# A change to a kernel

A Trainium2 kernel in raw Bass. Each change is traced through the code before it is run; then its result is given, and at the end why.

## The inputs

From the reference program:

~~~python
kernel_name = 'mk_cond_seq_d1_seqx_r4_1f72d1'
~~~

The reference program's inputs, by name, type and shape:

~~~text
x: float32 [16, 256, 288]
cond_1152: float32 [16, 288]
L0_cond_w_mod: float32 [288, 1728]
L0_cond_b_mod: float32 [1728]
L0_cond_w_qkv: float32 [288, 864]
L0_cond_b_qkv: float32 [864]
L0_cond_g_q: float32 [18]
L0_cond_g_k: float32 [18]
L0_cond_w_proj: float32 [288, 288]
L0_cond_b_proj: float32 [288]
L0_cond_w1: float32 [288, 1152]
L0_cond_b1: float32 [1152]
L0_cond_w2: float32 [1152, 288]
L0_cond_b2: float32 [288]
~~~

## The kernel

This version passes the check below. Parts that the changes do not touch are left out, as marked.

~~~python
import concourse.bass as bass
from concourse import mybir
from contextlib import ExitStack
F32 = mybir.dt.float32
F32R = mybir.dt.float32r
F16 = mybir.dt.float16
I32 = mybir.dt.int32
ALU = mybir.AluOpType
ACT = mybir.ActivationFunctionType
AX = mybir.AxisListType
BATCH, TOK, HID = 16, 256, 288
NH, HD, MLP = 16, 18, 1152
P = 128
TT = TOK // P
REST = HID - 2 * P
MT = MLP // P
QUADS = NH // 4
GROUPS = 2 * QUADS
MAXIMA = 2 * GROUPS
HALF = (3 * HID) // 2
VH = HID // 2
SLOT = 64
MROW = 3 * HD
# ... lines 24 to 28 left out
def cond_block_kernel(nc, x, cond, w_mod, b_mod, w_qkv, b_qkv, g_q, g_k, w_proj, b_proj, w1, b1, w2, b2, out):
    ctx = ExitStack()
    with ctx:
        def sb(name, shape, dt=F32):
            return ctx.enter_context(nc.sbuf_tensor(name, shape, dt))
# ... lines 34 to 36 left out
        bias_dram = nc.dram_tensor("bias_scratch", [BATCH, 2, 3 * HID], F32).ap()
        wq_hi = sb("wq_hi", [P, 2, 2, HALF], F32R)
        wq_lo = sb("wq_lo", [P, 2, 2, HALF], F32R)
        wq_c = sb("wq_c", [P, 2, HALF], F32R)
        wp_hi = sb("wp_hi", [P, 2, HID], F32R)
        wp_lo = sb("wp_lo", [P, 2, HID], F32R)
        wp_c = sb("wp_c", [P, HID], F32R)
        w1_hi = sb("w1_hi", [P, 2, MLP], F32R)
        w1_lo = sb("w1_lo", [P, 2, MLP], F32R)
        w1_c = sb("w1_c", [P, MLP], F32R)
        w2_hi = sb("w2_hi", [P, MT, HID], F32R)
        w2_lo = sb("w2_lo", [P, MT, HID], F32R)
        w2_raw = sb("w2_raw", [P, MT, HID])
        w2_b = sb("w2_b", [2, HID], F32R)
        ones2 = sb("ones2", [2, P], F32R)
        ident = sb("ident", [P, P])
        ident16 = sb("ident16", [P, P], F16)
        neg_half = sb("neg_half", [P, TT])
        gain = sb("gain", [P, HD])
        score_scale = sb("score_scale", [P, 1])
        columns = sb("columns", [P, BATCH, 6 + MT])
        sc1 = sb("sc1", [P, 3])
        sc2 = sb("sc2", [P, 3])
        bias2 = sb("bias2", [P, MT])
        b1_cols = sb("b1_cols", [P, MT])
        sh_hi = sb("sh_hi", [P, 2, BATCH], F32R)
        sh_lo = sb("sh_lo", [P, 2, BATCH], F32R)
        sh_c = sb("sh_c", [CB, BATCH], F32R)
        gate1 = sb("gate1", [P, HID])
        gate2 = sb("gate2", [P, HID])
        x_a = sb("x_a", [P, TT, HID])
        waited = sb("waited", [P, 1])
        warm = sb("warm", [1, 1])
        unused = sb("unused", [1, 1])
        xt_c = sb("xt_c", [P, TOK], F32R)
        stack = sb("stack", [P, TT, 2, NH, SLOT], F16)
        v = sb("v", [P, TT, NH, 32])
# ... lines 74 to 79 left out
        (x_a_in, bias_rows_in, sc1_in, x_b_in, gate1_in, sc2_in, gate2_in, bias2_in, x1_moved, out_stored,
         max_rows_in) = [sem(n) for n in (
             "x_a_in", "bias_rows_in", "sc1_in", "x_b_in", "gate1_in", "sc2_in", "gate2_in", "bias2_in",
             "x1_moved", "out_stored", "max_rows_in")]
        (ln1_stats, ln1_var, ln1_eps, ln1_rstd, xhat_ready, x_turned, xt_hi_kept, xt_lo_kept, qkv_done, squared,
         raw_kept, ssq_ready, newton, factor_ready, qk_normed, qk_hi_kept, qk_lo_kept, qk_turned, qk_kept,
         max_scores, max_done, max_split, max_turned, max_kept,
         v_spread) = [sem(n) for n in (
             "ln1_stats", "ln1_var", "ln1_eps", "ln1_rstd", "xhat_ready", "x_turned", "xt_hi_kept", "xt_lo_kept",
             "qkv_done", "squared", "raw_kept", "ssq_ready", "newton", "factor_ready", "qk_normed", "qk_hi_kept",
             "qk_lo_kept", "qk_turned", "qk_kept", "max_scores", "max_done", "max_split", "max_turned", "max_kept",
             "v_spread")]
        (scores_done, exps_done, pv_done, oT_kept, o_back, recip_ready, o_normed, o_turned, ot_hi_kept, ot_lo_kept,
         projected, gated1_ready, x1_ready, ln2_stats, ln2_var, ln2_eps, ln2_rstd, xhat2_ready, ln2_turned,
         lt_hi_kept, lt_lo_kept) = [sem(n) for n in (
             "scores_done", "exps_done", "pv_done", "oT_kept", "o_back", "recip_ready", "o_normed", "o_turned",
             "ot_hi_kept", "ot_lo_kept", "projected", "gated1_ready", "x1_ready", "ln2_stats", "ln2_var", "ln2_eps",
             "ln2_rstd", "xhat2_ready", "ln2_turned", "lt_hi_kept", "lt_lo_kept")]
# ... lines 98 to 104 left out
        with ExitStack() as prep:
# ... lines 106 to 116 left out
            gqk = tmp("gqk", [P, 2, HD])
            gprod = tmp("gprod", [P, HD])
            gmax = tmp("gmax", [P, 3])
            head_mean = tmp("head_mean", [P, 3, 2 * NH])
            bq_row = tmp("bq_row", [1, 3 * HID])
            bq_mean = tmp("bq_mean", [1, 2 * NH])
# ... lines 123 to 129 left out
            bias_parts_hi = tmp("bias_parts_hi", [BATCH, 2, HALF], F32R)
            bias_parts_lo = tmp("bias_parts_lo", [BATCH, 2, HALF], F32R)
            w1_rawc = tmp("w1_rawc", [CB, MLP])
            wp_raw = tmp("wp_raw", [P, 3, HID])
            (c_loaded, wm_in_0, wm_in_1, wm_in_2, wq_in, w1_in, wp_in, g_in, bq_in, small_in, id_set, set_up, silu_e, silu,
             cT_turned, cT_kept, mod_done, mod_kept, sh_turned, shT_kept, centred, brow_done, brow_kept,
             w1_hi_done, wp_hi_done, split_lo, rows_hi, rows_lo, rows_in, gains, rest_kept, pool_lo_done,
             wq_hi_done, ones_set, sh_split) = [tsem(n) for n in (
                 "c_loaded", "wm_in_0", "wm_in_1", "wm_in_2", "wq_in", "w1_in", "wp_in", "g_in", "bq_in", "small_in",
                 "id_set", "set_up", "silu_e", "silu", "cT_turned", "cT_kept", "mod_done", "mod_kept",
# ... lines 140 to 144 left out
            with nc.Block() as block:
                @block.sync
                def _(sp):
                    def two_tiles(w):
                        return w[0:2 * P].rearrange("(k p) n -> p k n", p=P)
                    def last_rows(w):
                        return w[None, 2 * P:HID].broadcast_to([3, REST, w.shape[1]])
# ... lines 152 to 203 left out
                    act.activation(w1_hi[:, 1, :], w1_raw[:, 1, :], ACT.Copy).then_inc(w1_hi_done, 1)
                    act.activation(w1_c[0:CB, :], w1_rawc[:, :], ACT.Copy).then_inc(w1_hi_done, 1)
                    keep_mod(3)
                    act.wait_ge(wp_in, 32)
                    act.activation(wp_hi[:, :, :], wp_raw[:, 0:2, :], ACT.Copy).then_inc(wp_hi_done, 1)
                    act.activation(wp_c[0:CB, :], wp_raw[0:CB, 2, :], ACT.Copy).then_inc(wp_hi_done, 1)
                    keep_mod(4)
                    keep_mod(5)
                @block.gpsimd
                def _(pool):
                    pool.memset(ident[:, :], 0.0).then_inc(id_set, 1)
                    pool.memset(ident16[:, :], 0.0).then_inc(id_set, 1)
                    pool.wait_ge(id_set, 2)
                    for n, m in enumerate((ident, ident16)):
                        pool.affine_select(out=m[:, :], in_=m[:, :], compare_op=ALU.not_equal, fill=1.0, base=0,
                                           pattern=[[-1, P]], channel_multiplier=1).then_inc(id_set, 1)
                    pool.memset(neg_half[:, :], -0.5).then_inc(set_up, 1)
                    pool.memset(v[:, :, :, HD:HD + 1], 1.0).then_inc(set_up, 1)
                    pool.memset(v[:, :, :, HD + 1:32], 0.0).then_inc(set_up, 1)
                    pool.memset(stack[:, :, 0, :, MROW:SLOT], 0.0).then_inc(set_up, 1)
                    pool.memset(stack[:, :, 1, :, MROW:MROW + 2], 1.0).then_inc(set_up, 1)
                    pool.memset(stack[:, :, 1, :, MROW + 2:SLOT], 0.0).then_inc(set_up, 1)
                    pool.wait_ge(set_up, 6)
                    low = ((w1_hi_done, 1, w1_lo[:, 0, :], w1_raw[:, 0, :], w1_hi[:, 0, :]),
                           (w1_hi_done, 2, w1_lo[:, 1, :], w1_raw[:, 1, :], w1_hi[:, 1, :]),
                           (w1_hi_done, 3, w1_c[2 * REST:CB, :], w1_rawc[2 * REST:CB, :], w1_c[2 * REST:CB, :]),
                           (wp_hi_done, 1, wp_lo[:, :, :], wp_raw[:, 0:2, :], wp_hi[:, :, :]),
                           (wp_hi_done, 2, wp_c[2 * REST:CB, :], wp_raw[2 * REST:CB, 2, :], wp_c[2 * REST:CB, :]))
                    for n, (hi_done, count, dst, src, hi) in enumerate(low):
                        pool.wait_ge(hi_done, count)
                        pool.tensor_tensor(dst, src, hi.bitcast(F32), ALU.subtract).then_inc(pool_lo_done, 1)
                        pool.wait_ge(pool_lo_done, n + 1)
                @block.vector
                def _(dve):
                    dve.memset(warm[:, :], 0.0).then_inc(warm_set, 1)
                    dve.memset(ones_row[:, :], 1.0).then_inc(ones_set, 1)
                    dve.memset(xt_c[CB:CK, :].bitcast(F32), 1.0)
                    dve.memset(ot_c[CB:CK, :].bitcast(F32), 1.0)
                    dve.memset(ones2[:, :].bitcast(F32), 1.0)
                    dve.memset(columns[CB:P, :, :], 0.0)
# ... lines 244 to 253 left out
                    for _, inv, c_ps, dst in parts:
                        dve.tensor_tensor(dst, c_ps, inv, ALU.mult).then_inc(cT_kept, 1)
                    dve.wait_ge(g_in, 32)
                    dve.tensor_tensor(gprod[:, :], gqk[:, 0, :], gqk[:, 1, :], ALU.mult).then_inc(gains, 1)
# ... lines 258 to 263 left out
                    dve.tensor_scalar_mul(score_scale[:, :], gmax[:, 1:2], float(HD) ** -0.5).then_inc(gains, 1)
                    dve.wait_ge(gains, 5)
                    dve.tensor_scalar(gain[:, :], gprod[:, :], gmax[:, 2:3], None, ALU.mult).then_inc(gains, 1)
                    dve.wait_ge(bq_in, 16)
                    dve.tensor_reduce(bq_mean[:, :], bq_row[:, 0:2 * HID].rearrange("p (h d) -> p h d", d=HD),
                                      AX.X, ALU.add).then_inc(centred, 1)
                    dve.wait_ge(wq_in, 32)
                    for k, rows in ((0, P), (1, P), (2, CB)):
                        dve.tensor_reduce(head_mean[0:rows, k, :], wqs[0:rows, k, 0:2 * HID].rearrange("p (h d) -> p h d", d=HD),
                                          AX.X, ALU.add).then_inc(centred, 1)
                    for k, rows in ((0, P), (1, P), (2, CB)):
                        dve.wait_ge(centred, 4)
                        w = wqs[0:rows, k, 0:2 * HID].rearrange("p (h d) -> p h d", d=HD)
                        dve.scalar_tensor_tensor(out=w, in0=head_mean[0:rows, k, :, None].broadcast_to([rows, 2 * NH, HD]),
                                                 scalar=-1.0 / HD, in1=w, op0=ALU.mult, op1=ALU.add).then_inc(centred, 1)
                    w = bq_row[:, 0:2 * HID].rearrange("p (h d) -> p h d", d=HD)
                    dve.scalar_tensor_tensor(out=w, in0=bq_mean[:, :, None].broadcast_to([1, 2 * NH, HD]),
                                             scalar=-1.0 / HD, in1=w, op0=ALU.mult, op1=ALU.add).then_inc(centred, 1)
                    def repeat_rest(n, chunk):
                        dve.wait_ge(mod_kept, chunk + 1)
                        last = mod[:, None, chunk * HID + 2 * P:(chunk + 1) * HID].broadcast_to([BATCH, 3, REST])
# ... lines 285 to 293 left out
                    for k in range(2):
                        wq_moves.append((wq_hi[:, k, :, 0:HID], wq_lo[:, k, :, 0:HID], wqs[:, k, 0:2 * HID].rearrange("p (c n) -> p c n", c=2)))
                        wq_moves.append((wq_hi[:, k, :, HID:HALF], wq_lo[:, k, :, HID:HALF], wqs[:, k, 2 * HID:].rearrange("p (c n) -> p c n", c=2)))
# ... lines 297 to 301 left out
                    dve.tensor_copy(wq_c[0:CB, :, HID:HALF], v_c).then_inc(wq_hi_done, 1)
# ... lines 303 to 309 left out
                    for dst, src in ((wq_c[2 * REST:CB, :, 0:HID], qk_c[2 * REST:CB]), (wq_c[2 * REST:CB, :, HID:HALF], v_c[2 * REST:CB])):
# ... lines 311 to 317 left out
                    pieces = (
                        (bias_parts_hi[:, 0, 0:HID], bias_parts_lo[:, 0, 0:HID], flat[:, 0:HID]),
                        (bias_parts_hi[:, 1, 0:VH], bias_parts_lo[:, 1, 0:VH], flat[:, HID:HALF]),
                        (bias_parts_hi[:, 1, VH:HID], bias_parts_lo[:, 1, VH:HID], flat[:, 512:512 + VH]),
                        (bias_parts_hi[:, :, HID:HALF], bias_parts_lo[:, :, HID:HALF],
                         flat[:, 512 + VH:512 + HALF].rearrange("b (c n) -> b c n", c=2)))
# ... lines 324 to 343 left out
                def _(pe):
# ... lines 345 to 375 left out
                    for half in range(2):
                        cols = slice(half * HALF, (half + 1) * HALF)
                        dst = ps_o[0:BATCH, 512 * half:512 * half + HALF]
# ... lines 379 to 393 left out
        qkv_raw = sb("qkv_raw", [P, TT, 2, HALF])
        squares = sb("squares", [P, TT, 2 * HID])
        ssq = sb("ssq", [P, TT, 2 * NH])
        qk_var = sb("qk_var", [P, TT, 2 * NH])
        qk_r = sb("qk_r", [P, TT, 2 * NH])
        qk_tmp = sb("qk_tmp", [P, TT, 2 * NH])
        q_factor = sb("q_factor", [P, TT, HID])
        qk_n = sb("qk_n", [P, TT, 2, HID])
        qT = sb("qT", [P, NH // 2, TOK], F16)
        kT = sb("kT", [P, NH // 2, TOK], F16)
        neg_max = sb("neg_max", [P, TT, 2, NH // 2])
        max_parts = sb("max_parts", [P, TT, 2, 2, NH // 2], F16)
        max_rows = sb("max_rows", [2 * NH, TOK], F16)
# ... lines 407 to 409 left out
        recip = sb("recip", [P, TT, NH])
# ... lines 411 to 417 left out
        var_eps2 = sb("var_eps2", [P, TT])
        rstd2 = sb("rstd2", [P, TT])
        xhat2 = sb("xhat2", [P, TT, WIDE])
        lt_hi = sb("lt_hi", [P, 2, TOK], F32R)
        lt_lo = sb("lt_lo", [P, 2, TOK], F32R)
        lt_c = sb("lt_c", [P, TOK], F32R)
# ... lines 424 to 431 left out
        def is_last(n):
            return isinstance(n, int) and n == BATCH - 1
        def ps_up(c):
            return ps_o if is_last(c) else ps_m
        def reuse(eng, semaphore, per_sequence, n):
            if not (isinstance(n, int) and n == 0):
                eng.wait_ge(semaphore, per_sequence * n)
# ... lines 439 to 449 left out
        with nc.Block() as block:
            @block.sync
            def _(sp):
                def body(l, q, a, b, c, d):
# ... lines 454 to 459 left out
                    if q is not None:
                        reuse(sp, xt_hi_kept, 3, q)
                        reuse(sp, xt_lo_kept, 3, q)
                        sp.dma_start(sc1[:, :], columns[:, q, 0:3]).then_inc(sc1_in, 16)
                        reuse(sp, qkv_done, 2, q)
                        sp.dma_start(wq_c[CB:CK, :, :].bitcast(F32), bias_dram[q].rearrange("r (c n) -> r c n", c=2)).then_inc(bias_rows_in, 16)
                    if d is not None:
                        reuse(sp, gated2_ready, 2, d)
                        sp.dma_start(gate2[:, :], gates_dram[d, 1, :].partition_broadcast(P)).then_inc(gate2_in, 16)
                    if b is not None:
                        reuse(sp, x1_ready, 2, b)
                        sp.dma_start(x_b[:, :, :], x_t[b]).then_inc(x_b_in, 16)
                        reuse(sp, gated1_ready, 2, b)
                        sp.dma_start(gate1[:, :], gates_dram[b, 0, :].partition_broadcast(P)).then_inc(gate1_in, 16)
                    if c is not None:
                        reuse(sp, lt_hi_kept, 3, c)
                        reuse(sp, lt_lo_kept, 3, c)
                        sp.dma_start(sc2[:, :], columns[:, c, 3:6]).then_inc(sc2_in, 16)
                        reuse(sp, gelu_done, MT, c)
                        sp.dma_start(bias2[:, :], columns[:, c, 6:6 + MT]).then_inc(bias2_in, 16)
                    if d is not None:
                        sp.wait_ge(y_ready, 2 * (d + 1))
                        sp.dma_start(out_t[d], y[:, :, :]).then_inc(out_stored, 16)
                    if c is not None:
                        sp.wait_ge(x1_ready, 2 * (c + 1))
                        sp.dma_start(x1_c[:, :, :], x1_new[:, :, :]).then_inc(x1_moved, 16)
                    if l is not None and not (isinstance(l, int) and l == 0):
                        reuse(sp, xhat_ready, 4, l)
                        sp.dma_start(x_a[:, :, :], x_t[l]).then_inc(x_a_in, 16)
                    if a is not None:
                        sp.wait_ge(max_kept, a + 1)
                        for parity in range(2):
                            row = SLOT * parity + MROW
                            sp.dma_start(qT[row:row + 2, :, :], max_rows[NH * parity:NH * (parity + 1), :]).then_inc(max_rows_in, 16)
# ... lines 494 to 496 left out
            def _(pe):
                def attend(a, b, filler):
                    def pv(g):
                        quad, kt = g // 2, g % 2
                        pe.wait_ge(exps_done, GROUPS * b + g + 1)
# ... lines 502 to 504 left out
                                           probs[:, g % 2, at:at + TOK], start=(kt == 0), stop=(kt == 1))
                        mm.then_inc(pv_done, 1)
                    filler(0)
                    pe.wait_ge(max_rows_in, 32 * (b + 1))
                    reuse(pe, gated1_ready, 2, b)
                    for g in range(GROUPS):
                        quad, kt = g // 2, g % 2
                        if g >= 2:
                            pe.wait_ge(exps_done, GROUPS * b + g - 1)
                        for j in range(4):
                            h = 4 * quad + j
                            at = SLOT * (h % 2)
                            mm = pe.matmul(ps_s[g % 2][:, place(j):place(j) + TOK], kT[at:at + MROW + 2, h // 2, kt * P:(kt + 1) * P],
                                           qT[at:at + MROW + 2, h // 2, :], start=True, stop=True)
                        mm.then_inc(scores_done, 1)
# ... lines 520 to 526 stand in the diff
                            pv(g - 1)
                    pv(GROUPS - 1)
                def turn(src, dst):
                    for k in range(3):
                        for t in range(TT):
                            rows = P if k < 2 else CB
                            mm = pe.transpose(dst[0:rows, k * TOK + t * P:k * TOK + (t + 1) * P], src[:, t, k * P:k * P + rows], ident[:, :])
                    return mm
                def turn_x(q, b):
                    pe.wait_ge(xhat_ready, 4 * (q + 1))
                    reuse(pe, raw_kept, 2, q)
                    if b is not None:
                        pe.wait_ge(oT_kept, 2 * (b + 1))
                    turn(xhat, ps_o).then_inc(x_turned, 1)
                def qkv(q, t, half):
# ... lines 542 to 545 left out
                    if t == 1 and half == 0:
                        pe.wait_ge(raw_kept, 2 * q + 1)
                    tok = slice(t * P, (t + 1) * P)
                    dst = ps_o[:, 512 * half:512 * half + HALF]
# ... lines 550 to 556 left out
                def turn_qk(a, b, t):
                    pe.wait_ge(qk_hi_kept, 4 * a + 2 * t + 2)
                    pe.wait_ge(qk_lo_kept, 4 * a + 2 * t + 2)
                    if b is not None:
                        pe.wait_ge(exps_done, GROUPS * b + GROUPS - 1 + t)
                    dst = ps_s[t][:, :].bitcast(F16)
                    for c in range(2):
                        for j in range(NH // 2):
# ... lines 565 to 580 left out
                def turn_max(a):
                    pe.wait_ge(max_split, 2 * (a + 1))
                    dst = ps_s1[:, :].bitcast(F16)
                    for t in range(TT):
                        mm = pe.transpose(dst[0:2 * NH, t * P:(t + 1) * P],
                                          max_parts[:, t].rearrange("p a s j -> p (a s j)"), ident16[:, :])
                    mm.then_inc(max_turned, 1)
                def turn_o_back(a, b):
                    pe.wait_ge(oT_kept, 2 * (b + 1))
                    pe.wait_ge(exps_done, GROUPS * (b + 1))
                    if a is not None:
# ... lines 592 to 611 left out
                def turn_ln2(c):
                    pe.wait_ge(xhat2_ready, 4 * (c + 1))
                    if is_last(c):
                        pe.wait_ge(oT_kept, 2 * (c + 1))
                    else:
                        reuse(pe, gated2_ready, 2, c)
                    turn(xhat2, ps_up(c)).then_inc(ln2_turned, 1)
                def mlp_up(c, m):
                    if m == 0:
                        pe.wait_ge(lt_hi_kept, 3 * (c + 1))
                        pe.wait_ge(lt_lo_kept, 3 * (c + 1))
                    if m >= 2:
                        pe.wait_ge(gelu_done, MT * c + m - 1)
                    dst = ps_up(c)[:, 512 * (m % 2):512 * (m % 2) + TOK]
                    cols = slice(m * P, (m + 1) * P)
                    for k in range(2):
                        pe.matmul(dst, w1_hi[:, k, cols], lt_hi[:, k, :], start=(k == 0), stop=False)
                        pe.matmul(dst, w1_hi[:, k, cols], lt_lo[:, k, :], start=False, stop=False)
                        pe.matmul(dst, w1_lo[:, k, cols], lt_hi[:, k, :], start=False, stop=False)
                    pe.matmul(dst, w1_c[0:CB, cols], lt_c[0:CB, :], start=False, stop=True).then_inc(up_done, 1)
                def mlp_down(c, first, last):
# ... lines 633 to 635 left out
                    for n in range(first, last):
# ... lines 637 to 639 left out
                        if r == 0:
                            if is_last(c):
                                reuse(pe, gated2_ready, 2, c)
# ... lines 643 to 666 left out
                PIECE = 2 * (3 * MT + 1) // GROUPS
                def body(l, q, a, b, c, d):
                    Q, A, B, C, D = (n is not None for n in (q, a, b, c, d))
                    def filler(g):
                        if D:
                            mlp_down(d, g * PIECE, (g + 1) * PIECE)
                    def up(first, last):
                        if C:
                            for m in range(first, last):
                                mlp_up(c, m)
                    def max_of(first, last):
                        if A:
                            maxima(a, first, last)
                    first = isinstance(a, int) and a == 0
                    if B:
# ... lines 682 to 688 stand in the diff
                        turn_qk(a, b, 0)
                    if Q:
                        turn_x(q, b)
                    if A:
                        if isinstance(a, int) and a == 0:
                            pe.wait_ge(bias2_set, 1)
                        turn_qk(a, b, 1)
                    if C and B:
# ... lines 697 to 725 stand in the diff
                        turn_max(a)
                    if Q and first:
                        qkv(q, 1, 0)
                        qkv(q, 1, 1)
                    up(5, 9)
                    if isinstance(q, int) and q == 0:
                        bias2_of_all()
                iterations(pe, body)
            @block.scalar
            def _(act):
                def exps(b, g):
                    act.wait_ge(scores_done, GROUPS * b + g + 1)
                    if g >= 2:
                        act.wait_ge(pv_done, GROUPS * b + g - 1)
                    act.activation(probs[:, g % 2, :], ps_s[g % 2][:, :], ACT.Exp, scale=score_scale[:, 0:1]).then_inc(exps_done, 1)
                def keep_oT(b, half):
                    act.wait_ge(pv_done, GROUPS * b + 4 * half + 4)
                    if half == 0:
                        reuse(act, o_back, 2, b)
                    act.activation(oT[:, half * 512:(half + 1) * 512], ps_o[:, half * 512:(half + 1) * 512], ACT.Copy).then_inc(oT_kept, 1)
                def keep_hi(n, ps, turned, scales_in, scales, hi, stacked, kept, used, used_per):
                    act.wait_ge(turned, n + 1)
                    act.wait_ge(scales_in, 16 * (n + 1))
                    reuse(act, used, used_per, n)
                    for k in range(2):
                        act.activation(hi[:, k, :], ps[:, k * TOK:(k + 1) * TOK], ACT.Copy, scale=scales[:, k:k + 1]).then_inc(kept, 1)
                    act.activation(stacked[0:CB, :], ps[0:CB, 512:512 + TOK], ACT.Copy, scale=scales[0:CB, 2:3]).then_inc(kept, 1)
                def keep_o_hi(b):
                    act.wait_ge(o_turned, b + 1)
                    reuse(act, projected, 2, b)
                    act.activation(ot_hi[:, :, :].rearrange("p k t -> p (k t)"), ps_s0[:, 0:512], ACT.Copy).then_inc(ot_hi_kept, 1)
                    act.activation(ot_c[0:CB, :], ps_s0[0:CB, 512:512 + TOK], ACT.Copy).then_inc(ot_hi_kept, 1)
                def square(a, t):
                    act.wait_ge(raw_kept, 2 * a + t + 1)
                    reuse(act, ssq_ready, 2, a)
                    act.activation(squares[:, t, :].rearrange("p (c n) -> p c n", c=2), qkv_raw[:, t, :, 0:HID], ACT.Square).then_inc(squared, 1)
                def keep_raw(q, t):
# ... lines 763 to 769 stand in the diff
                        reuse(act, qk_turned, 4, a)
                    for c, second in ((0, 2), (1, 1)):
                        act.wait_ge(qk_normed, 4 * a + 2 * t + c + 1)
                        dst = stack[:, t, c, :, 0:MROW].rearrange("p h (s d) -> p h s d", d=HD)[:, :, 0:second + 1:second, :]
                        src = qk_n[:, t, c, :].rearrange("p (h d) -> p h d", d=HD)[:, :, None, :].broadcast_to([P, NH, 2, HD])
                        act.activation(dst, src, ACT.Copy).then_inc(qk_hi_kept, 1)
                def keep_max(a):
                    act.wait_ge(max_turned, a + 1)
                    reuse(act, max_rows_in, 32, a)
                    act.activation(max_rows[:, :], ps_s1[0:2 * NH, :].bitcast(F16)[:, 0:TOK], ACT.Copy).then_inc(max_kept, 1)
                def gelu(c, m):
                    if m == 0:
                        act.wait_ge(bias2_in, 16 * (c + 1))
                        reuse(act, g_lo_kept, MT, c)
                        reuse(act, down_done, 2, c)
                    act.wait_ge(up_done, MT * c + m + 1)
                    act.activation(g_full[:, m, :], ps_up(c)[:, 512 * (m % 2):512 * (m % 2) + TOK], ACT.Gelu_apprx_tanh,
# ... lines 787 to 796 left out
                def body(l, q, a, b, c, d):
                    Q, A, B, C, D = (n is not None for n in (q, a, b, c, d))
# ... lines 799 to 801 left out
                    for g in range(GROUPS):
# ... lines 803 to 808 left out
                        if A and g in (3, 5):
# ... lines 810 to 812 left out
                    if Q:
                        keep_hi(q, ps_o, x_turned, sc1_in, sc1, xt_hi, xt_c, xt_hi_kept, qkv_done, 2)
                    if C:
                        keep_hi(c, ps_up(c), ln2_turned, sc2_in, sc2, lt_hi, lt_c, lt_hi_kept, up_done, MT)
                    if C:
                        act.activation(unused[:, :], warm[:, :], ACT.Gelu_apprx_tanh)
                    if Q:
                        keep_raw(q, 0)
                    if C:
# ... lines 822 to 826 left out
                    if C:
# ... lines 828 to 830 left out
                    if Q:
                        square(q, 0)
                    if C:
# ... lines 834 to 837 left out
                    if Q:
                        keep_raw(q, 1)
                    if A and not first:
                        keep_max(a)
                    if C:
                        gelu(c, 5)
                    if Q:
                        square(q, 1)
                    if C:
# ... lines 847 to 851 left out
                    if A:
# ... lines 853 to 855 left out
            def _(dve):
# ... lines 857 to 866 left out
                def normalise(n, src, mo, rs, rs_ready, dst, ready, turned):
                    dve.wait_ge(rs_ready, n + 1)
                    reuse(dve, turned, 1, n)
                    for t in range(TT):
                        dve.tensor_scalar(dst[:, t, 0:2 * P], src[:, t, 0:2 * P], mo[:, t, 0:1], rs[:, t:t + 1],
                                          ALU.subtract, ALU.mult).then_inc(ready, 1)
                        dve.tensor_scalar(dst[:, t, 2 * P:WIDE].rearrange("p (r n) -> p r n", r=3),
                                          src[:, t, None, 2 * P:HID].broadcast_to([P, 3, REST]), mo[:, t, 0:1], rs[:, t:t + 1],
                                          ALU.subtract, ALU.mult).then_inc(ready, 1)
                def keep_lo(n, ps, scales, hi, lo, stacked, hi_kept, kept):
                    dve.wait_ge(hi_kept, 3 * n + 2)
                    for k in range(2):
                        dve.scalar_tensor_tensor(out=lo[:, k, :], in0=ps[:, k * TOK:(k + 1) * TOK], scalar=scales[:, k:k + 1],
                                                 in1=hi[:, k, :].bitcast(F32), op0=ALU.mult, op1=ALU.subtract).then_inc(kept, 1)
                    dve.wait_ge(hi_kept, 3 * n + 3)
# ... lines 882 to 887 stand in the diff
                                      ot_hi[:, :, :].rearrange("p k t -> p (k t)").bitcast(F32), ALU.subtract).then_inc(ot_lo_kept, 1)
                    dve.wait_ge(ot_hi_kept, 2 * b + 2)
                    mid = slice(REST, 2 * REST)
                    dve.tensor_tensor(ot_c[mid, :], ps_s0[mid, 512:512 + TOK], ot_c[mid, :].bitcast(F32), ALU.subtract).then_inc(ot_lo_kept, 1)
                def o_over_sum(b):
                    reuse(dve, o_turned, 1, b)
                    for t in range(TT):
                        dve.wait_ge(o_back, 2 * b + t + 1)
                        heads = ps_s0[:, t * 512:(t + 1) * 512].rearrange("p (h e) -> p h e", e=32)
                        dve.reciprocal(recip[:, t, :], heads[:, :, HD]).then_inc(recip_ready, 1)
                        dve.wait_ge(recip_ready, 2 * b + t + 1)
                        dve.tensor_tensor(o_n[:, t, 0:HID].rearrange("p (h d) -> p h d", d=HD), heads[:, :, 0:HD],
                                          recip[:, t, :, None].broadcast_to([P, NH, HD]), ALU.mult).then_inc(o_normed, 1)
                    dve.wait_ge(o_normed, 3 * b + 2)
                    dve.tensor_copy(o_n[:, :, HID:WIDE].rearrange("p t (r n) -> p t r n", r=2),
                                    o_n[:, :, None, 2 * P:HID].broadcast_to([P, TT, 2, REST])).then_inc(o_normed, 1)
                def sum_squares(a, t):
                    dve.wait_ge(squared, 2 * a + t + 1)
                    dve.tensor_reduce(ssq[:, t, :], squares[:, t, :].rearrange("p (h d) -> p h d", d=HD), AX.X, ALU.add).then_inc(ssq_ready, 1)
                def rsqrt(a):
# ... lines 908 to 910 left out
                    def link(ins):
                        ins.then_inc(newton, 1)
# ... lines 913 to 915 left out
                    link(dve.tensor_scalar(var, flat(ssq), 1.0 / HD, EPS, ALU.mult, ALU.add))
                    link(dve.tensor_scalar(r.bitcast(I32), var.bitcast(I32), -0.5, RSQRT_SEED, ALU.mult, ALU.add))
                    for _ in range(3):
                        link(dve.scalar_tensor_tensor(out=tmp, in0=r, scalar=-0.5, in1=r, op0=ALU.mult, op1=ALU.mult))
                        link(dve.tensor_tensor(tmp, tmp, var, ALU.mult))
                        link(dve.scalar_tensor_tensor(out=r, in0=tmp, scalar=1.5, in1=r, op0=ALU.add, op1=ALU.mult))
                def norm_qk(a, t):
                    if t == 0:
                        reuse(dve, qk_lo_kept, 4, a)
                        reuse(dve, qk_hi_kept, 4, a)
                    heads = lambda u: u.rearrange("p (h d) -> p h d", d=HD)
                    dve.wait_ge(factor_ready, 2 * a + t + 1)
                    dve.tensor_tensor(heads(qk_n[:, t, 0, :]), heads(qkv_raw[:, t, 0, 0:HID]), heads(q_factor[:, t, :]), ALU.mult).then_inc(qk_normed, 1)
                    dve.tensor_tensor(heads(qk_n[:, t, 1, :]), heads(qkv_raw[:, t, 1, 0:HID]),
                                      qk_r[:, t, NH:2 * NH, None].broadcast_to([P, NH, HD]), ALU.mult).then_inc(qk_normed, 1)
                def keep_qk(a, t, b):
                    if b is not None and t == 0:
                        dve.wait_ge(scores_done, GROUPS * (b + 1))
                    src = ps_s[t][:, :].bitcast(F16)
                    for c, dst in ((0, qT), (1, kT)):
                        dve.wait_ge(qk_turned, 4 * a + 2 * t + c + 1)
                        dve.tensor_copy(dst[:, :, t * P:(t + 1) * P],
                                        src[:, c * 1024:(c + 1) * 1024].rearrange("p (j n) -> p j n", n=P)).then_inc(qk_kept, 1)
                def row_max(a, first, last):
                    for u in range(first, last):
                        quad, qt, parity = u // 4, u // 2 % 2, u % 2
                        dve.wait_ge(max_scores, MAXIMA * a + u + 1)
# ... lines 943 to 956 stand in the diff
                    dve.tensor_copy(max_parts[:, :, :, 0, :], neg_max[:, :, :, :]).then_inc(max_split, 1)
                    dve.wait_ge(max_split, 2 * a + 1)
                    dve.tensor_tensor(max_parts[:, :, :, 1, :], neg_max[:, :, :, :], max_parts[:, :, :, 0, :], ALU.subtract).then_inc(max_split, 1)
                def gate(n, t, done, gate_in, src, g, dst, ready, used):
                    if t == 0:
                        dve.wait_ge(gate_in, 16 * (n + 1))
                        reuse(dve, used, 2, n)
                    dve.wait_ge(done, 2 * n + t + 1)
                    dve.tensor_tensor(dst[:, t, :], src[:, 0:HID], g[:, :], ALU.mult).then_inc(ready, 1)
                def body(l, q, a, b, c, d):
                    Q, A, B, C, D = (n is not None for n in (q, a, b, c, d))
                    if Q:
                        moments_of(q, x_a_in, 16, x_a, stats, moments, var_eps, ln1_stats, ln1_var, ln1_eps)
                    if A:
                        norm_qk(a, 0)
                        norm_qk(a, 1)
                    if Q:
                        normalise(q, x_a, moments, rstd, ln1_rstd, xhat, xhat_ready, x_turned)
                    if C:
# ... lines 976 to 981 stand in the diff
                        normalise(c, x1_new, moments2, rstd2, ln2_rstd, xhat2, xhat2_ready, ln2_turned)
                    if D:
                        gate(d, 1, down_done, gate2_in, ps_m[:, 0:], gate2, gated2, gated2_ready, y_ready)
                    def max_of(first, last):
                        if A:
                            row_max(a, first, last)
                    if isinstance(a, int) and a == 0:
                        dve.wait_ge(bias2_done, 1)
                        dve.tensor_tensor(columns[:, :, 6:6 + MT].rearrange("p b m -> p m b"),
                                          ps_s1[:, 0:MT * BATCH].rearrange("p (m b) -> p m b", m=MT),
# ... lines 992 to 1012 stand in the diff
                        gate(b, 0, projected, gate1_in, ps_s0[:, 0:], gate1, gated1, gated1_ready, x1_ready)
                        gate(b, 1, projected, gate1_in, ps_s0[:, 512:], gate1, gated1, gated1_ready, x1_ready)
                    if Q:
                        sum_squares(q, 0)
                        sum_squares(q, 1)
                        rsqrt(q)
                iterations(dve, body)
            @block.gpsimd
            def _(pool):
                def power(n, ve, eps_added, rs, ready):
                    pool.wait_ge(eps_added, n + 1)
                    pool.tensor_tensor(rs[:, :], ve[:, :], neg_half[:, :], ALU.pow).then_inc(ready, 1)
                def factor(a, t):
                    if t == 0:
                        pool.wait_ge(newton, NEWTON * (a + 1))
                    pool.tensor_tensor(q_factor[:, t, :].rearrange("p (h d) -> p h d", d=HD),
                                       qk_r[:, t, 0:NH, None].broadcast_to([P, NH, HD]),
                                       gain[:, None, :].broadcast_to([P, NH, HD]), ALU.mult).then_inc(factor_ready, 1)
                def keep_qk_lo(a, t):
                    for c, lo in ((0, 1), (1, 2)):
                        pool.wait_ge(qk_hi_kept, 4 * a + 2 * t + c + 1)
# ... lines 1034 to 1039 stand in the diff
                    reuse(pool, xhat2_ready, 4, b)
                    for t in range(TT):
                        pool.wait_ge(gated1_ready, 2 * b + t + 1)
                        pool.tensor_tensor(x1_new[:, t, :], x_b[:, t, :], gated1[:, t, :], ALU.add).then_inc(x1_ready, 1)
                def keep_g_lo(c, m):
                    if m == 0:
                        reuse(pool, down_done, 2, c)
                    pool.wait_ge(g_hi_kept, MT * c + m + 1)
                    pool.tensor_tensor(g_lo[:, m, :], g_full[:, m, :], g_hi[:, m, :].bitcast(F32), ALU.subtract).then_inc(g_lo_kept, 1)
                def add_x1(d):
                    pool.wait_ge(x1_moved, 16 * (d + 1))
                    reuse(pool, out_stored, 16, d)
                    for t in range(TT):
                        pool.wait_ge(gated2_ready, 2 * d + t + 1)
                        pool.tensor_tensor(y[:, t, :], x1_c[:, t, :], gated2[:, t, :], ALU.add).then_inc(y_ready, 1)
                def body(l, q, a, b, c, d):
                    Q, A, B, C, D = (n is not None for n in (q, a, b, c, d))
                    if A:
                        factor(a, 0)
                        factor(a, 1)
                    if Q:
                        power(q, var_eps, ln1_eps, rstd, ln1_rstd)
                    if isinstance(q, int) and q == 0:
                        pool.wait_ge(w2_hi_done, 1)
                        pool.tensor_tensor(w2_lo[:, :, :], w2_raw[:, :, :], w2_hi[:, :, :].bitcast(F32), ALU.subtract).then_inc(w2_lo_done, 1)
                    if C and not is_last(c):
# ... lines 1066 to 1081 stand in the diff
        'L0_cond_g_k', 'L0_cond_w_proj', 'L0_cond_b_proj', 'L0_cond_w1', 'L0_cond_b1', 'L0_cond_w2', 'L0_cond_b2']
_OUT = ((BATCH, TOK, HID), 'float32')
def kernel(**inputs):
    import numpy as _np
    import concourse.bacc as _bacc
    from concourse import mybir as _mybir
    from concourse.bass_utils import run_bass_kernel_spmd as _run
    nc = _bacc.Bacc("TRN2", target_bir_lowering=False, num_devices=1)
    arrays, args = {}, []
    for name in _INS:
        a = _np.ascontiguousarray(inputs[name])
        arrays[f"in_{name}_dram"] = a
        args.append(nc.dram_tensor(f"in_{name}_dram", a.shape, _mybir.dt.from_np(a.dtype), kind="ExternalInput").ap())
    shape, dtype = _OUT
    args.append(nc.dram_tensor("out_0_dram", shape, _mybir.dt.from_np(_np.dtype(dtype)), kind="ExternalOutput").ap())
# ... lines 1097 to 1099 left out
~~~

## The check

Each version is built for the chip and then run in the instruction-level simulator with its race detector on. The run must end, and the outputs must be finite and agree with the reference within bounds. A version can fail by a data race, a semaphore race, a deadlock, NaN or inf, wrong values, a read of memory that it has not written, or a refusal by the build. The simulator fills memory that was never written with NaN and refuses most reads of bytes that still belong to an earlier tile.

## Change 1, to the kernel above

~~~diff
--- before.py
+++ after.py
@@ -520,7 +520,7 @@
                         if g >= 1:
                             filler(g)
                         if g == 1:
-                            pe.wait_ge(v_spread, b + 1)
+                            pe.wait_ge(v_spread, 2 * (b + 1))
                             if a is not None:
                                 pe.wait_ge(raw_kept, 2 * (a + 1))
                         if g >= 1:
@@ -682,7 +682,7 @@
                         attend(a, b, filler)
                     else:
                         for g in range(GROUPS):
-                            if C and g == 3:
+                            if C and g == 2:
                                 turn_ln2(c)
                             filler(g)
                     if A:
@@ -697,29 +697,31 @@
                         turn_ln2(c)
                     if B:
                         turn_o_back(a, b)
+                    max_of(0, 2)
                     if Q:
                         qkv(q, 0, 0)
+                    max_of(2, 4)
+                    if Q:
                         qkv(q, 0, 1)
-                    max_of(0, 2)
                     up(0, 2)
                     if B:
                         turn_o(b)
-                    max_of(2, 4)
+                    max_of(4, 6)
                     up(2, 3)
-                    max_of(4, 6)
+                    max_of(6, 8)
                     if Q and not first:
                         qkv(q, 1, 0)
-                    max_of(6, 8)
+                    max_of(8, 9)
                     if B:
                         project(b, 0)
-                    max_of(8, 10)
+                    max_of(9, 11)
                     if B:
                         project(b, 1)
-                    max_of(10, 12)
+                    max_of(11, 13)
                     up(3, 4)
-                    max_of(12, 14)
+                    max_of(13, 15)
                     up(4, 5)
-                    max_of(14, 16)
+                    max_of(15, 16)
                     if Q and not first:
                         qkv(q, 1, 1)
                     if A:
@@ -763,7 +765,7 @@
                     act.wait_ge(qkv_done, 2 * q + t + 1)
                     if t == 0:
                         reuse(act, qk_normed, 4, q)
-                        reuse(act, v_spread, 1, q)
+                        reuse(act, v_spread, 2, q)
                     act.activation(qkv_raw[:, t, :, :], ps_o[:, :].rearrange("p (c n) -> p c n", c=2)[:, :, 0:HALF], ACT.Copy).then_inc(raw_kept, 1)
                 def keep_qk_hi(a, t):
                     if t == 0:
@@ -882,6 +884,9 @@
                     mid = slice(REST, 2 * REST)
                     dve.scalar_tensor_tensor(out=stacked[mid, :], in0=ps[mid, 512:512 + TOK], scalar=scales[mid, 2:3],
                                              in1=stacked[mid, :].bitcast(F32), op0=ALU.mult, op1=ALU.subtract).then_inc(kept, 1)
+                def keep_mlp_lo(c):
+                    dve.wait_ge(sc2_in, 16 * (c + 1))
+                    keep_lo(c, ps_up(c), sc2, lt_hi, lt_lo, lt_c, lt_hi_kept, lt_lo_kept)
                 def keep_o_lo(b):
                     dve.wait_ge(ot_hi_kept, 2 * b + 1)
                     dve.tensor_tensor(ot_lo[:, :, :].rearrange("p k t -> p (k t)"), ps_s0[:, 0:512],
@@ -943,14 +948,6 @@
                         dve.tensor_reduce(neg_max[:, qt, parity, 2 * quad:2 * quad + 2],
                                           ps_s1[:, 512 * parity:512 * (parity + 1)].rearrange("p (j n) -> p j n", j=2), AX.X, ALU.max,
                                           negate=True).then_inc(max_done, 1)
-                def spread_v(a, b):
-                    if b is not None:
-                        dve.wait_ge(pv_done, GROUPS * (b + 1))
-                    for t in range(TT):
-                        dve.wait_ge(raw_kept, 2 * a + t + 1)
-                        ins = dve.tensor_copy(v[:, t, :, 0:HD].rearrange("p (c h) d -> p c h d", c=2),
-                                              qkv_raw[:, t, :, HID:HALF].rearrange("p c (h d) -> p c h d", d=HD))
-                    ins.then_inc(v_spread, 1)
                 def split_max(a):
                     dve.wait_ge(max_done, MAXIMA * (a + 1))
                     reuse(dve, max_turned, 1, a)
@@ -976,6 +973,7 @@
                         moments_of(c, x1_ready, 2, x1_new, stats2, moments2, var_eps2, ln2_stats, ln2_var, ln2_eps)
                     if is_last(c):
                         normalise(c, x1_new, moments2, rstd2, ln2_rstd, xhat2, xhat2_ready, ln2_turned)
+                        keep_mlp_lo(c)
                     if D:
                         gate(d, 0, down_done, gate2_in, ps_m[:, 512:], gate2, gated2, gated2_ready, y_ready)
                     if C and not is_last(c):
@@ -992,21 +990,19 @@
                                           b1_cols[:, :, None].broadcast_to([P, MT, BATCH]), ALU.add).then_inc(bias2_set, 1)
                     if A:
                         keep_qk(a, 0, b)
+                        keep_qk(a, 1, b)
                     if Q:
                         dve.wait_ge(sc1_in, 16 * (q + 1))
                         keep_lo(q, ps_o, sc1, xt_hi, xt_lo, xt_c, xt_hi_kept, xt_lo_kept)
-                    if A:
-                        spread_v(a, b)
-                        keep_qk(a, 1, b)
-                    if C:
-                        dve.wait_ge(sc2_in, 16 * (c + 1))
-                        keep_lo(c, ps_up(c), sc2, lt_hi, lt_lo, lt_c, lt_hi_kept, lt_lo_kept)
+                    max_of(0, 2)
+                    if C and not is_last(c):
+                        keep_mlp_lo(c)
                     if B:
                         o_over_sum(b)
-                    max_of(0, 4)
+                    max_of(2, 6)
                     if B:
                         keep_o_lo(b)
-                    max_of(4, 16)
+                    max_of(6, 16)
                     if A:
                         split_max(a)
                     if B:
@@ -1034,6 +1030,13 @@
                         pool.tensor_tensor(stack[:, t, c, :, lo * HD:(lo + 1) * HD],
                                            qk_n[:, t, c, :].rearrange("p (h d) -> p h d", d=HD),
                                            stack[:, t, c, :, 0:HD], ALU.subtract).then_inc(qk_lo_kept, 1)
+                def spread_v(a, b):
+                    if b is not None:
+                        pool.wait_ge(pv_done, GROUPS * (b + 1))
+                    for t in range(TT):
+                        pool.wait_ge(raw_kept, 2 * a + t + 1)
+                        raw_v = qkv_raw[:, t, :, HID:HALF].rearrange("p c (h d) -> p c h d", d=HD)
+                        pool.tensor_tensor(v[:, t, :, 0:HD].rearrange("p (c h) d -> p c h d", c=2), raw_v, raw_v, ALU.max).then_inc(v_spread, 1)
                 def add_x(b):
                     pool.wait_ge(x_b_in, 16 * (b + 1))
                     reuse(pool, x1_moved, 16, b)
@@ -1066,16 +1069,20 @@
                         add_x(c)
                     if A:
                         keep_qk_lo(a, 0)
-                    if C:
+                    if C and not is_last(c):
                         power(c, var_eps2, ln2_eps, rstd2, ln2_rstd)
                     if A:
                         keep_qk_lo(a, 1)
                     if D:
                         add_x1(d)
+                    if A:
+                        spread_v(a, b)
                     if C:
                         for m in range(MT):
                             if is_last(b) and m == 3:
                                 add_x(b)
+                            if is_last(b) and m == 5:
+                                power(b, var_eps2, ln2_eps, rstd2, ln2_rstd)
                             keep_g_lo(c, m)
                 iterations(pool, body)
 _INS = ['x', 'cond_1152', 'L0_cond_w_mod', 'L0_cond_b_mod', 'L0_cond_w_qkv', 'L0_cond_b_qkv', 'L0_cond_g_q',
~~~

### Trace

1. Hunks in order.
- PE `attend`: v_spread threshold becomes 2*(b+1).
- PE non-B branch: `turn_ln2(c)` moves from g==3 to g==2 (ps_o, ln2_turned).
- PE body: the sixteen maxima (ps_s1 banks, max_scores/max_done) are re-split, the first two going before `qkv(q,0,0)`.
- ACT `keep_raw`: v_spread reuse becomes 2 per sequence.
- DVE: `keep_mlp_lo` is added and `spread_v` removed. For the last c, `keep_mlp_lo` runs right after `normalise`.
- DVE body: `keep_qk(a,1,b)` moves before `keep_lo(q)`, and row_max is split 0-2, 2-6, 6-16.
- Pool: `spread_v` arrives as a max of raw_v with itself. `power` for the last sequence moves into the previous iteration at m==5.

2. v_spread counts. Pool increments once per t, so after sequence a the value is 2(a+1). PE waits 2(b+1): for b=0 it is 2, for b=7 it is 16, for b=15 it is 32. ACT waits 2*q: q=0 is skipped, q=1 needs 2 (a=0, both tiles), q=15 needs 30. Only Pool increments it, so no other increment can meet these waits. The units agree.

3. Operands of Pool's `spread_v`. `qkv_raw[:, t, :, HID:HALF]` is [128,2,144], split into [128,2,8,18]; the destination `v[:, t, :, 0:HD]` is [128,16,18], split into [128,2,8,18]. Both are F32 in SBUF, and the Trainium skill bars GpSimd only from PSUM. max(x,x) is x, so values stay put. Column HD and the padding were set by the prep memsets and are not rewritten.

4. Waits that left DVE with `spread_v`: pv_done and raw_kept, plus what v_spread implied about DVE progress. Pool carries both waits itself: `pool.wait_ge(pv_done, GROUPS * (b + 1))` guards the old v that pv reads, and `raw_kept, 2*a+t+1` guards the source.
Did another DVE instruction lean on them? `norm_qk` runs earlier, behind factor_ready, whose chain goes newton, ssq, squared, raw_kept. `o_over_sum` waits on o_back. `keep_qk` has its own scores_done wait.
Did PE or ACT lean on v_spread for DVE progress? qkv overwrites ps_o, which `keep_lo(q)` reads; the wait head of `qkv` is left out, but its order against keep_lo is not altered. pv's write to ps_o stands behind raw_kept 2(a+1). The overwrite of qkv_raw keeps `qk_normed, 4` and v_spread at both tiles. Closed on the printed lines.

5. Could Pool reach `spread_v` too late for ACT's `keep_raw(q,0)`? Before it Pool runs factor, power(q), add_x(c), keep_qk_lo(a,0), power(c), keep_qk_lo(a,1), add_x1(d). These need DVE's moments and gates of d, ACT's qk_hi and DMAs; gate(d,·) needs mlp_down(d), which runs in PE's fillers. None needs qkv of this q. pv_done comes from `attend`, earlier on PE. No cycle.

6. `keep_qk(a,1,b)` before `keep_lo(q)`. It needs qk_turned 4a+4, from `turn_qk(a,b,1)`, which PE issues after `turn_x(q)`. turn_x needs xhat_ready (DVE earlier), raw_kept 2q and oT_kept. turn_qk needs hi/lo kept from ACT and Pool, and exps_done. For a=0 it also waits bias2_set, which DVE raises before keep_qk. None waits on keep_lo. The qT and kT columns it overwrites were released at t==0 by `scores_done, GROUPS*(b+1)`.

7. Maxima order, middle trip. PE: turn_ln2, turn_o_back, max 0-1, qkv(0,0), max 2-3, qkv(0,1), up 0-1, turn_o, max 4-5, up 2, max 6-7, qkv(1,0), max 8, project 0.
DVE: keep_qk, keep_lo(q), row 0-1, keep_mlp_lo, o_over_sum, row 2-5, keep_o_lo, row 6-15.
- max 2-3 reuses the parity banks, so it needs rows 0-1, which wait on max 0-1, issued earlier, and stand behind keep_lo(q); that needs ACT's keep_hi(q) after turn_x, not qkv.
- up 0-1 needs lt_lo from keep_mlp_lo, which follows row 1 only.
- turn_o needs o_normed, which needs o_back, issued earlier.
- max 4-5 needs rows 2-3; max 6-7 needs rows 4-5, all before keep_o_lo.
- max 8 needs row 6, hence keep_o_lo, hence ACT's keep_o_hi after turn_o.
ACT's exact gelu placement is left out. Before the change max 6-7 already needed row 4, behind keep_o_lo, with only up(2,3) and qkv(1,0) ahead; max 8 has the same work ahead now.

8. The odd splits 8-9, 9-11, … 15-16 cover 0 to 15 once each. row_max decodes each u alone: u=8 is parity 0, quad 2; u=15 is parity 1, quad 3. The body of `maxima` is left out, though its calls take a plain first/last range. The banks are in ps_s1, while turn_o_back, turn_o and project use ps_s0. Since keep_qk(a,1) now precedes more DVE work, ps_s1 is released earlier, not later.

9. The last sequence's power. At b=15, c=14, Pool does add_x(15) at m==3 and then waits `ln2_eps` for 16 at m==5. Who raises it? DVE's `moments_of(c=15)` in the *next* iteration. Is this a cycle? DVE finishes the b=15 iteration with gates of 15, already needed by add_x. It enters c=15 with Q and A absent, and moments_of needs x1_ready 32, given at m==3. Neither needs g_lo of c=14, m≥5; that is consumed by mlp_down(14) in PE's later fillers. ACT's gelus of 14 do not wait on those g_lo either. Pool therefore resumes.
rstd2 reuse: `reuse(pool, xhat2_ready, 4, b)` inside add_x(15) waits for 60, so normalise(14) has read rstd2. power(15) runs once, since the C branch excludes the last c, and ln2_rstd reaches 16.

10. Last c on DVE: normalise, then keep_mlp_lo, before gate(14,0). It needs sc2_in 256 and lt_hi_kept 47, then 48. SP issues sc2 before its y_ready wait; its gate2 load needs only earlier gates. PE reaches turn_ln2(15) after fillers 0 and 1; these write ps_m, while `ps_up(15)` is ps_o. ACT's keep_hi then runs. gate(14) is delayed, but PE's remaining fillers for d=14 follow turn_ln2 without needing it; the later gated2 wait belongs to d=15.
lt_lo reuse: keep_hi waited up_done 135, and DVE follows through lt_hi_kept. In ps_o, DVE reads the first bank only after both ACT reads of it, and the second only after `hi_kept, 3*n+3`, so the banks do not collide.

11. Edges. With q=0, A is absent and nothing of spread_v runs. With a=0, b is None, and v has no earlier pv reader. `keep_mlp_lo` is defined before use, and `is_last(None)` is false.

12. Weighing: no printed line gives a cycle, an unguarded overwrite or a miscount. The riskiest access is Pool's write of v with ACT's later overwrite of qkv_raw, closed by `reuse(act, v_spread, 2, q)` and the pv_done wait. The riskiest wait is power(15) at m==5, closed by add_x(15) at m==3. What remains open is in the left-out bodies of maxima and the ACT loop. The forecast is that the version will pass.

Verdict before the run: it passes the check (chance of passing: 87 in 100).

### Result

The version was refused by the build.

~~~text
AssertionError: tensor_tensor on nc.gpsimd: max with in0 dt.float32, in1 dt.float32 and out dt.float32 has no Pool-engine datapath: with a floating-point out the Pool engine runs only pow, or add, subtract and mult on floating-point inputs (neuron-cc: NCC_IBIR766 "the Pool engine only supports pow/add/subtract/mult for float TensorTensor", or NCC_IXCG966 / NCC_IXCG083 when in0 is a 32- or 64-bit integer); use nc.vector.tensor_tensor
  line 443, in iterations: some(i)
  line 441, in some: body(*(n if 0 <= n < BATCH else None for n in (i + 3, i + 2, i + 1, i, i - 1, i - 2)))
  line 1079, in body: spread_v(a, b)
  line 1039, in spread_v: pool.tensor_tensor(v[:, t, :, 0:HD].rearrange("p (c h) d -> p c h d", c=2), raw_v, raw_v, ALU.max).then_inc(v_spread, 1)
~~~

## Trying a fix

The message refuses `tensor_tensor` on nc.gpsimd with max when in0, in1 and out are all float32: with a floating-point out, Pool runs only pow, or add, subtract and mult on floating-point inputs. Its frame at line 1039 is the `pool.tensor_tensor(... raw_v, raw_v, ALU.max)` that the change added in `spread_v`; line 1079 is the call that it added in Pool's body. `v` has the default dtype F32, and the message gives float32 for the source too. So the operator is at fault, not shapes, waits or counts. The other printed Pool `tensor_tensor` calls use subtract, mult, add or pow. A repair must move the values unchanged, stay on Pool and increment `v_spread` once per tile. A plain `tensor_copy` does this; moving the call back to the vector engine would undo the change.

~~~diff
--- before.py
+++ after.py
@@ -1037,5 +1037,5 @@
                         pool.wait_ge(raw_kept, 2 * a + t + 1)
                         raw_v = qkv_raw[:, t, :, HID:HALF].rearrange("p c (h d) -> p c h d", d=HD)
-                        pool.tensor_tensor(v[:, t, :, 0:HD].rearrange("p (c h) d -> p c h d", c=2), raw_v, raw_v, ALU.max).then_inc(v_spread, 1)
+                        pool.tensor_copy(v[:, t, :, 0:HD].rearrange("p (c h) d -> p c h d", c=2), raw_v).then_inc(v_spread, 1)
                 def add_x(b):
                     pool.wait_ge(x_b_in, 16 * (b + 1))
~~~

The Trainium skill's GPSIMD Engine Reference lists `tensor_copy` among Pool's operations, and both operands lie in SBUF with the shape [128, 2, 8, 18] that the vector copy had. Values, waits and the two increments per sequence stay as traced. The refusal came before any run, so a fault in the re-split maxima, in the earlier `keep_mlp_lo` or in `power` at m == 5 could still show; the printed waits show no cycle, so a pass is likely. Chance of passing: 85 in 100.

The patched version passed the check.

The run confirms the swap: with `pool.tensor_copy` in `spread_v` the version builds and passes, though it was not run on a chip. The patch cures the fault for the check. It adds no wait or count and gives up no part of the change; the copy stays on Pool. The other hunks passed only together, so none is proven alone.

## Why change 1 failed

The rule that decides the case comes from the build's message: an operator that is legal for a `tensor_tensor` on the vector engine need not exist on Pool, and the output's dtype helps to decide which do. It is applied while the instruction is being traced, at the first `body` in which `a` is not None, before any semaphore or race could matter. Before the change these values were moved by `dve.tensor_copy`, which is neither on Pool nor a `tensor_tensor`, so the rule did not reach them.

On a chip. The build refuses this version, so no program exists and nothing reaches a chip.

The trace in hindsight. Step 3 went wrong. It tested the operands of `spread_v` by shape, dtype and memory and then argued "max(x,x) is x, so values stay put". That a Pool `tensor_tensor` has a float max was assumed. One GPSIMD table of the Trainium skill names elementwise add/mul/max as work that is merely slower there, so that table alone could mislead. The code gave a hint: no other printed Pool `tensor_tensor` uses `ALU.max`.

Step 12 repeated the error: it ranked orderings as the riskiest items and placed what was still open in left-out lines, while the fault stood in a printed one. The patched version keeps the change's other hunks and passes in the simulator, which agrees with the conclusions of steps 2 and 4 to 11 without proving each argument.

To carry over. When elementwise work moves to the Pool engine, check the ALU operation together with the dtypes: by the message, a Pool `tensor_tensor` with a floating-point out allows only pow, or add, subtract and mult on floating-point inputs. A `tensor_tensor` operator that no other printed Pool call uses is worth checking against that list.
